# Phase-1 loads issued per batch element instead of per pair, with the load semaphores, the context buffer and the store accounting reworked to match

A Trainium2 kernel in raw Bass, reviewed for correctness before it was run.

## The reference

~~~python
import numpy as np
import jax
import jax.numpy as jnp
def _softmax(x, axis=-1):
    return jax.nn.softmax(x, axis=axis)
def _gelu(x):
    return jax.nn.gelu(x, approximate=True)
def _silu(x):
    return jax.nn.silu(x)
def _sigmoid(x):
    return jax.nn.sigmoid(x)
def _layernorm(x, axis=-1, eps=1e-05):
    m = jnp.mean(x, axis=axis, keepdims=True)
    v = jnp.var(x, axis=axis, keepdims=True)
    return (x - m) / jnp.sqrt(v + eps)
def _scatter_add(tgt, idx, src, axis=0):
    return tgt.at[idx].add(src)
def _segment_sum(src, seg, n):
    return jax.ops.segment_sum(src, seg, n)
kernel_name = 'mk_flamingo_gated_d1_seqx_r4_a5a2f7'
def setup_inputs(seed: int=0):
    np.random.seed(seed)
    _w = jnp.asarray
    def _rec_inputs():
        import jax
        import jax.numpy as jnp
        _rk = jax.random.key(seed)
        x = -0.0002928 + 1 * jax.random.normal(jax.random.fold_in(_rk, 1), (16, 256, 256), jnp.float32)
        _lenS = 256 - jax.random.randint(jax.random.fold_in(_rk, 7), (16,), 0, max(1, 256 // 4) + 1, jnp.int32)
        _lenS2 = 256 - jax.random.randint(jax.random.fold_in(_rk, 8), (16,), 0, max(1, 256 // 4) + 1, jnp.int32)
        _ctx_1024P = jax.random.normal(jax.random.fold_in(_rk, 11), (16, 16, 256), jnp.float32)
        _ctx_1024c = jax.random.dirichlet(jax.random.fold_in(_rk, 511), 0.3 * jnp.ones((16,), jnp.float32), (16, 256))
        _ctx_1024t = jnp.einsum('bsk,bkd->bsd', _ctx_1024c, _ctx_1024P)
        _ctx_1024t = _ctx_1024t * jax.lax.rsqrt(jnp.mean(jnp.square(_ctx_1024t)) + 1e-12) * 0.953939
        ctx_1024 = -1.39393e-06 + 0.999914 * (_ctx_1024t + 0.3 * jax.random.normal(jax.random.fold_in(_rk, 611), (16, 256, 256), jnp.float32))
        _g = jax.random.normal(jax.random.fold_in(_rk, 9001), (2, 1), jnp.float32)
        _g = jnp.sign(_g) * jnp.maximum(jnp.abs(_g), 1.0) + (_g == 0) * 1.0
        g_xattn = _g[0]
        g_ffn = _g[1]
        return (x, ctx_1024, g_xattn, g_ffn)
    x, ctx_1024, g_xattn, g_ffn = _rec_inputs()
    def _L0_xattn_setup():
        import jax, jax.numpy as jnp
        import numpy as np
        B, S, H, NH = (2, 512, 256, 4)
        DH = H // NH
        EPS = 1e-06
        def _parallel_stabilized(qh, kh, vh, ig, fg):
            log_fg = jax.nn.log_sigmoid(fg)
            cs = jnp.cumsum(log_fg, axis=2)
            ltr = jnp.tril(jnp.ones((qh.shape[2], qh.shape[2]), dtype=bool))
            log_fg_mat = jnp.where(ltr, cs - jnp.swapaxes(cs, 2, 3), -jnp.inf)
            log_D = log_fg_mat + jnp.swapaxes(ig, 2, 3)
            max_log_D = jnp.max(log_D, axis=-1, keepdims=True)
            D = jnp.exp(log_D - max_log_D)
            qk = jnp.einsum('bhsd,bhtd->bhst', qh, kh) / jnp.sqrt(jnp.float32(DH))
            C = qk * D
            normalizer = jnp.maximum(jnp.abs(jnp.sum(C, axis=-1, keepdims=True)), jnp.exp(-max_log_D))
            return jnp.einsum('bhst,bhtd->bhsd', C / (normalizer + EPS), vh)
        key = jax.random.key(seed)
        ks = jax.random.split(key, 6)
        q = jax.random.normal(ks[0], (B, S, H), dtype=jnp.float32)
        k = jax.random.normal(ks[1], (B, S, H), dtype=jnp.float32)
        v = jax.random.normal(ks[2], (B, S, H), dtype=jnp.float32)
        igate_kernel = jax.random.normal(ks[3], (3 * H, NH), dtype=jnp.float32) * 0.02
        fgate_kernel = jax.random.normal(ks[4], (3 * H, NH), dtype=jnp.float32) * 0.02
        igate_bias = jax.random.normal(ks[5], (NH,), dtype=jnp.float32) * 0.1
        fgate_bias = jnp.linspace(3.0, 6.0, NH, dtype=jnp.float32)
        outnorm_scale = jnp.ones((H,), dtype=jnp.float32)
        return {'q': q, 'k': k, 'v': v, 'igate_kernel': igate_kernel, 'igate_bias': igate_bias, 'fgate_kernel': fgate_kernel, 'fgate_bias': fgate_bias, 'outnorm_scale': outnorm_scale}
    _L0_xattn_all = _L0_xattn_setup()
    _L0_xattn_in = {k: v for k, v in _L0_xattn_all.items() if k in ('igate_kernel', 'igate_bias', 'fgate_kernel', 'fgate_bias', 'outnorm_scale')}
    del _L0_xattn_all
    def _L0_ffn_setup():
        import jax, jax.numpy as jnp
        import numpy as np
        key = jax.random.key(seed)
        kx, kw = jax.random.split(key)
        x = jax.random.normal(kx, (32, 1024, 256), dtype=jnp.float32)
        weight = jax.random.normal(kw, (256, 256), dtype=jnp.float32) * 0.01
        return {'x': x, 'weight': weight}
    _L0_ffn_all = _L0_ffn_setup()
    _L0_ffn_in = {k: v for k, v in _L0_ffn_all.items() if k in ('weight',)}
    del _L0_ffn_all
    return {'x': x, 'ctx_1024': ctx_1024, 'g_xattn': g_xattn, 'g_ffn': g_ffn, 'L0_xattn_igate_kernel': _L0_xattn_in['igate_kernel'], 'L0_xattn_igate_bias': _L0_xattn_in['igate_bias'], 'L0_xattn_fgate_kernel': _L0_xattn_in['fgate_kernel'], 'L0_xattn_fgate_bias': _L0_xattn_in['fgate_bias'], 'L0_xattn_outnorm_scale': _L0_xattn_in['outnorm_scale'], 'L0_ffn_weight': _L0_ffn_in['weight']}
def reference(x, ctx_1024, g_xattn, g_ffn, L0_xattn_igate_kernel, L0_xattn_igate_bias, L0_xattn_fgate_kernel, L0_xattn_fgate_bias, L0_xattn_outnorm_scale, L0_ffn_weight):
    import jax
    import jax.numpy as jnp
    def _L0_xattn_ref(q, k, v, igate_kernel, igate_bias, fgate_kernel, fgate_bias, outnorm_scale):
        import jax, jax.numpy as jnp
        import numpy as np
        B, S, H, NH = (2, 512, 256, 4)
        DH = H // NH
        EPS = 1e-06
        def _parallel_stabilized(qh, kh, vh, ig, fg):
            log_fg = jax.nn.log_sigmoid(fg)
            cs = jnp.cumsum(log_fg, axis=2)
            ltr = jnp.tril(jnp.ones((qh.shape[2], qh.shape[2]), dtype=bool))
            log_fg_mat = jnp.where(ltr, cs - jnp.swapaxes(cs, 2, 3), -jnp.inf)
            log_D = log_fg_mat + jnp.swapaxes(ig, 2, 3)
            max_log_D = jnp.max(log_D, axis=-1, keepdims=True)
            D = jnp.exp(log_D - max_log_D)
            qk = jnp.einsum('bhsd,bhtd->bhst', qh, kh) / jnp.sqrt(jnp.float32(DH))
            C = qk * D
            normalizer = jnp.maximum(jnp.abs(jnp.sum(C, axis=-1, keepdims=True)), jnp.exp(-max_log_D))
            return jnp.einsum('bhst,bhtd->bhsd', C / (normalizer + EPS), vh)
        Bq, Sq, Hq = q.shape
        x = jnp.concatenate([q, k, v], axis=-1)
        ig = x @ igate_kernel + igate_bias
        fg = x @ fgate_kernel + fgate_bias
        ig = jnp.transpose(ig, (0, 2, 1))[..., None]
        fg = jnp.transpose(fg, (0, 2, 1))[..., None]
        qh = jnp.transpose(q.reshape(Bq, Sq, NH, DH), (0, 2, 1, 3))
        kh = jnp.transpose(k.reshape(Bq, Sq, NH, DH), (0, 2, 1, 3))
        vh = jnp.transpose(v.reshape(Bq, Sq, NH, DH), (0, 2, 1, 3))
        h = _parallel_stabilized(qh, kh, vh, ig, fg)
        mean = jnp.mean(h, axis=-1, keepdims=True)
        var = jnp.mean((h - mean) ** 2, axis=-1, keepdims=True)
        h_norm = (h - mean) * jax.lax.rsqrt(var + 1e-05)
        h_norm = h_norm * outnorm_scale.reshape(1, NH, 1, DH)
        out = jnp.transpose(h_norm, (0, 2, 1, 3)).reshape(Bq, Sq, Hq)
        return out
    def _L0_ffn_ref(x, weight):
        import jax, jax.numpy as jnp
        import numpy as np
        b_weight = jnp.sign(weight)
        return jnp.einsum('bsi,oi->bso', x, b_weight)
    x = x + jnp.tanh(g_xattn[0]) * _L0_xattn_ref(_layernorm(x, axis=-1), ctx_1024, ctx_1024, L0_xattn_igate_kernel, L0_xattn_igate_bias, L0_xattn_fgate_kernel, L0_xattn_fgate_bias, L0_xattn_outnorm_scale)
    x = x + jnp.tanh(g_ffn[0]) * _L0_ffn_ref(_layernorm(x, axis=-1), L0_ffn_weight)
    return x
_drawn_inputs = setup_inputs
def setup_inputs(seed=0):
    import zlib
    import numpy as np
    out = dict(_drawn_inputs(seed))
    spreads = {'L0_xattn_outnorm_scale': (1.0, 0.2)}
    factors = {}
    for name, (base, spread) in spreads.items():
        noise = np.random.default_rng([zlib.crc32(name.encode()), seed]).standard_normal(out[name].shape)
        drawn = base * np.exp(spread * noise) if base else spread * noise
        out[name] = jnp.asarray(drawn.astype(out[name].dtype))
    for name, factor in factors.items():
        out[name] = (out[name] * factor).astype(out[name].dtype)
    return out
~~~

## The kernel before

This version passed the check below.

~~~python
import math
from contextlib import ExitStack
import concourse.bass as bass
from concourse import mybir
def build(nc, x, ctx, g_xattn, g_ffn, igate_kernel, igate_bias, fgate_kernel, fgate_bias,
          outnorm_scale, ffn_weight, out):
    fp32 = mybir.dt.float32
    ALU = mybir.AluOpType
    ACT = mybir.ActivationFunctionType
    AX = mybir.AxisListType
    P = 128
    B, S, H = x.shape
    NH = igate_bias.shape[0]
    DH = H // NH
    NBLK = S // P
    NCH = H // P
    ROWS = B * NH
    VW = DH + 1
    NG = 3 * NH
    LN_EPS = 1e-5
    EPS = 1e-6
    SCALE = math.sqrt(DH)
    SLOTS1 = 4
    DW = S + P
    x_v = x.rearrange("(q j) (k p) d -> q p j k d", j=2, p=P)
    ctx_v = ctx.rearrange("(q j) (k p) d -> q p j k d", j=2, p=P)
    out_v = out.rearrange("b (k p) d -> b p k d", p=P)
    NPAIR = B // 2
    es = ExitStack()
    with es:
        def sb(name, shape, dt=fp32):
            return es.enter_context(nc.sbuf_tensor(name, shape, dt))
        def pb(name, shape):
            return es.enter_context(nc.psum_tensor(name, shape, fp32))
        def sem(name):
            return es.enter_context(nc.semaphore(name))
        X = sb("X", [P, B, NBLK, H])
        V1 = sb("V1", [P, B, NBLK, NH, VW])
        QKT = sb("QKT", [P, B, 2, NCH, S])
        qkt = [sb(f"qkt{u}", [P, 2, NCH, S]) for u in range(SLOTS1)]
        ctx_in = [sb(f"ctx_in{p}", [P, 2, NBLK, H]) for p in range(2)]
        xn = [sb(f"xn{u}", [P, NBLK, H])[:] for u in range(2)]
        ident = sb("ident", [P, P])
        wi = sb("wi", [P, 3 * NCH, NH])
        wf = sb("wf", [P, 3 * NCH, NH])
        wg = sb("wg", [P, 2 * NCH, NG])
        gbias = sb("gbias", [P, 2 * NH])
        gates_in = sb("gates_in", [P, 2])
        tanh_g = sb("tanh_g", [P, 2])
        scale_in = sb("scale_in", [P, H])
        scale_g = sb("scale_g", [P, H])
        w_in = sb("w_in", [P, NCH, H])
        w_pos = sb("w_pos", [P, NCH, H])
        w_neg = sb("w_neg", [P, NCH, H])
        sgnT = sb("sgnT", [P, NCH, H])
        stats = [sb(f"stats{u}", [P, NBLK, 6]) for u in range(2)]
        mv = [sb(f"mv{u}", [P, NBLK, 2]) for u in range(2)]
        veps = [sb(f"veps{u}", [P, NBLK]) for u in range(2)]
        rstd = [sb(f"rstd{u}", [P, NBLK]) for u in range(2)]
        half_neg = sb("half_neg", [P, NBLK * NH])
        G = sb("G", [P, B, NBLK, NG])
        gi = sb("gi", [P, NBLK, ROWS])
        gf = sb("gf", [P, NBLK, ROWS])
        gabs = sb("gabs", [P, NBLK, ROWS])
        gexp = sb("gexp", [P, NBLK, ROWS])
        gln = sb("gln", [P, NBLK, ROWS])
        logf = sb("logf", [P, NBLK, ROWS])
        zeros = sb("zeros", [ROWS, S])
        cs = sb("cs", [ROWS, S])
        a_row = sb("a_row", [ROWS, S])
        m_row = sb("m_row", [ROWS, S])
        maxd_row = sb("maxd_row", [ROWS, S])
        a_col = sb("a_col", [P, NBLK, ROWS])
        floor_col = sb("floor_col", [P, NBLK, ROWS])
        m_all = [qkt[2 + u][:].rearrange("p w c s -> p (w c) s") for u in range(2)]
        D = [sb(f"D{u}", [P, NH, DW]) for u in range(2)]
        C = [sb(f"C{u}", [P, NH, DW]) for u in range(2)]
        sq, hn, hsc = (ctx_in[i // 2][:, i % 2].rearrange("p k (h d) -> p (k h) d", d=DH) for i in range(3))
        x2T = ctx_in[1][:, 1]
        ssq = sb("ssq", [P, NBLK * NH])[:]
        nrm_a = sb("nrm_a", [P, NBLK * NH])
        nrm_b = sb("nrm_b", [P, NBLK * NH])
        nrm_c = sb("nrm_c", [P, NBLK * NH])
        nrm_d = sb("nrm_d", [P, NBLK * NH])
        var_n = sb("var_n", [P, NBLK * NH])
        zed = sb("zed", [P, NBLK * NH])
        hrs = sb("hrs", [P, NBLK * NH])
        m_dram = nc.dram_tensor("m_scratch", [ROWS, S], fp32, kind="Internal").ap()
        bank_n = [pb(f"bank_n{u}", [P, NBLK, 512]) for u in range(2)]
        bank_a = [pb(f"bank_a{u}", [P, 512]) for u in range(2)]
        bank_x = pb("bank_x", [P, 512])[:]
        bank_f = pb("bank_f", [P, 512])[:]
        ps_q = [bank_n[u][:, 0, :] for u in range(2)]
        ps_c = [bank_n[u][:, 1, :] for u in range(2)]
        ps_g = [bank_a[u][:, 0:NBLK * NG].rearrange("p (k g) -> p k g", k=NBLK) for u in range(2)]
        ps_irow = bank_x[0:ROWS, 0:S]
        ps_frow = bank_f[0:ROWS, 0:S]
        ps_cols = bank_n[0][:, 0, 0:2 * NBLK * ROWS].rearrange("p (w k r) -> p w k r", w=2, k=NBLK)
        ps_w = bank_n[1][:, 0, :]
        ps_num = [bank_n[u][:, :, 0:NH * VW].rearrange("p k (h v) -> p k h v", h=NH) for u in range(2)]
        ps_qk = bank_a
        ps_x = bank_x
        ps_f = bank_f
        consts_in = sem("consts_in")
        x_in = [sem(f"x_in{p}") for p in range(2)]
        c_in = [sem(f"c_in{p}") for p in range(2)]
        ident_zeroed, ident_ready, ones_ready, half_ready = sem("ident_zeroed"), sem("ident_ready"), sem("ones_ready"), sem("half_ready")
        zeros_ready = sem("zeros_ready")
        wg_mean0, wg_ready = sem("wg_mean0"), sem("wg_ready")
        tanh_done, scale_done = sem("tanh_done"), sem("scale_done")
        stats_done, mv_done, veps_done, rstd_done, xn_done = sem("stats_done"), sem("mv_done"), sem("veps_done"), sem("rstd_done"), sem("xn_done")
        qT_done, cT_done, qT_copied, cT_copied = sem("qT_done"), sem("cT_done"), sem("qT_copied"), sem("cT_copied")
        gates_done, gates_copied, v_done = sem("gates_done"), sem("gates_copied"), sem("v_done")
        qkt_saved = [sem(f"qkt_saved{u}") for u in range(SLOTS1)]
        w_split, w_sign, w_turned, w_copied = sem("w_split"), sem("w_sign"), sem("w_turned"), sem("w_copied")
        gi_done, gf_done, gabs_done, gexp_done, gln_done, logf_done = (sem("gi_done"), sem("gf_done"), sem("gabs_done"),
                                                                     sem("gexp_done"), sem("gln_done"), sem("logf_done"))
        irow_done, frow_done, cs_done, a_done, m_done, maxd_done = (sem("irow_done"), sem("frow_done"), sem("cs_done"),
                                                                  sem("a_done"), sem("m_done"), sem("maxd_done"))
        cols_done, cols_copied, m_saved = sem("cols_done"), sem("cols_copied"), sem("m_saved")
        qkt_in = [sem(f"qkt_in{u}") for u in range(2)]
        m_in = [sem(f"m_in{u}") for u in range(2)]
        d_done, mask_done, qk_done, c_done, num_done = sem("d_done"), sem("mask_done"), sem("qk_done"), sem("c_done"), sem("num_done")
        sq_done, ssq_done, na_done, nb_done, nc_done, nd_done = (sem("sq_done"), sem("ssq_done"), sem("na_done"),
                                                               sem("nb_done"), sem("nc_done"), sem("nd_done"))
        varn_done, zed_done, hrs_done, hn_done, hsc_done, x2_done = (sem("varn_done"), sem("zed_done"), sem("hrs_done"),
                                                                   sem("hn_done"), sem("hsc_done"), sem("x2_done"))
        stats2_done, mv2_done, veps2_done, rstd2_done, xn2_done = (sem("stats2_done"), sem("mv2_done"), sem("veps2_done"),
                                                                 sem("rstd2_done"), sem("xn2_done"))
        x2T_done, x2T_copied, ffn_done, out_done = sem("x2T_done"), sem("x2T_copied"), sem("ffn_done"), sem("out_done")
        stored = [sem(f"stored{u}") for u in range(2)]
        held = {e: sem(f"held_{e}") for e in ("SP", "Pool", "DVE")}
        N_CONST_LOADS = 8
        def need(eng, s, count):
            if not (isinstance(count, int) and count <= 0):
                eng.wait_ge(s, count)
        def hold(eng, s, count):
            if isinstance(count, int):
                need(eng, s, count)
            else:
                eng.wait_ge(s, count).then_inc(held[eng.engine.name], 1)
        block = es.enter_context(nc.Block())
        LAST2 = B + 3
        @block.sync
        def _(sp):
            def load_pair(p, q, turn):
                if not (isinstance(turn, int) and turn == 0):
                    hold(sp, x_in[p], 16 * turn)
                    hold(sp, c_in[p], 16 * turn)
                    hold(sp, v_done, 4 * turn - 2 + 2 * p)
                sp.dma_start(X[:, bass.ds(2 * q, 2)], x_v[q]).then_inc(x_in[p], 16)
                sp.dma_start(ctx_in[p][:], ctx_v[q]).then_inc(c_in[p], 16)
            def save_qkt(n, u):
                hold(sp, qT_copied, n + 1)
                hold(sp, cT_copied, n + 1)
                sp.dma_start(QKT[:, n], qkt[u][:]).then_inc(qkt_saved[u], 16)
            load_pair(0, 0, 0)
            sp.dma_start(wi[:], igate_kernel.rearrange("(c p) h -> p c h", p=P)).then_inc(consts_in, 16)
            sp.dma_start(wf[:], fgate_kernel.rearrange("(c p) h -> p c h", p=P)).then_inc(consts_in, 16)
            sp.dma_start(gbias[:, 0:NH], igate_bias.partition_broadcast(P)).then_inc(consts_in, 16)
            sp.dma_start(gbias[:, NH:2 * NH], fgate_bias.partition_broadcast(P)).then_inc(consts_in, 16)
            sp.dma_start(gates_in[:, 0:1], g_xattn.partition_broadcast(P)).then_inc(consts_in, 16)
            sp.dma_start(gates_in[:, 1:2], g_ffn.partition_broadcast(P)).then_inc(consts_in, 16)
            sp.dma_start(scale_in[:], outnorm_scale.partition_broadcast(P)).then_inc(consts_in, 16)
            sp.dma_start(w_in[:], ffn_weight.rearrange("(c p) i -> p c i", p=P)).then_inc(consts_in, 16)
            load_pair(1, 1, 0)
            with sp.Fori(0, B // 4 - 1) as turn:
                for p in range(2):
                    save_qkt(4 * turn + 2 * p, 2 * p)
                    save_qkt(4 * turn + 2 * p + 1, 2 * p + 1)
                    load_pair(p, 2 * turn + 2 + p, turn + 1)
            for u in range(SLOTS1):
                save_qkt(B - 4 + u, u)
            sp.wait_ge(m_done, 1)
            sp.dma_start(m_dram, m_row[:]).then_inc(m_saved, 16)
            sp.wait_ge(m_saved, 16)
            for u in range(SLOTS1):
                sp.wait_ge(qkt_saved[u], 16 * (B // 4))
            sp.wait_ge(gates_done, B)
            def load2(n, u, turn):
                hold(sp, qk_done, 4 * (n - 1))
                hold(sp, d_done, 4 * (n - 1))
                if not (isinstance(turn, int) and turn == 0):
                    hold(sp, qkt_in[u], 16 * turn)
                    hold(sp, m_in[u], 16 * turn)
                sp.dma_start(m_all[u], m_dram[bass.ds(NH * n, NH), :].rearrange("h s -> (h s)").partition_broadcast(P)
                             ).then_inc(m_in[u], 16)
                sp.dma_start(qkt[u][:], QKT[:, n]).then_inc(qkt_in[u], 16)
            def store(n, u, turn):
                hold(sp, out_done, n + 1)
                if not (isinstance(turn, int) and turn == 0):
                    hold(sp, stored[u], 16 * turn)
                sp.dma_start(out_v[n], X[:, n]).then_inc(stored[u], 16)
            for n in range(4):
                load2(n, n % 2, n // 2)
            with sp.Fori(0, (B - 4) // 2) as turn:
                for u in range(2):
                    load2(2 * turn + 4 + u, u, turn + 2)
                    store(2 * turn + u, u, turn)
            for n in range(B - 4, B):
                store(n, n % 2, n // 2)
            for u in range(2):
                sp.wait_ge(stored[u], 16 * (B // 2))
        @block.gpsimd
        def _(pool):
            nc.gpsimd.memset(ident[:], 0.0).then_inc(ident_zeroed, 1)
            nc.gpsimd.memset(half_neg[:], -0.5).then_inc(half_ready, 1)
            nc.gpsimd.memset(V1[:, :, :, :, DH:VW].rearrange("p b k h o -> p (b k h) o"), 1.0).then_inc(ones_ready, 1)
            nc.gpsimd.memset(zeros[:], 0.0).then_inc(zeros_ready, 1)
            pool.wait_ge(ident_zeroed, 1)
            nc.gpsimd.affine_select(out=ident[:], in_=ident[:], compare_op=ALU.not_equal, fill=1.0, base=0,
                                    pattern=[[-1, P]], channel_multiplier=1).then_inc(ident_ready, 1)
            pool.wait_ge(half_ready, 1)
            def rsqrt1(n, u):
                pool.wait_ge(mv_done, 2 * n + 2)
                hold(pool, rstd_done, n - 1)
                nc.gpsimd.tensor_scalar(veps[u % 2][:], mv[u % 2][:, :, 1], LN_EPS, None, ALU.add).then_inc(veps_done, 1)
                pool.wait_ge(veps_done, n + 1)
                need(pool, xn_done, 2 * (n - 1))
                nc.gpsimd.tensor_tensor(rstd[u % 2][:], veps[u % 2][:], half_neg[:, 0:NBLK], ALU.pow).then_inc(rstd_done, 1)
            def centre_v(n, u):
                pool.wait_ge(gates_copied, n + 1)
                mean = G[:, n, :, 2 * NH:NG]
                last = None
                for k in range(NBLK):
                    last = nc.gpsimd.tensor_tensor(
                        V1[:, n, k, :, 0:DH],
                        ctx_in[u // 2][:, u % 2, k, :].rearrange("p (h d) -> p h d", h=NH),
                        mean[:, k, :].unsqueeze(2).to_broadcast([P, NH, DH]), ALU.add)
                last.then_inc(v_done, 1)
            for n in range(SLOTS1):
                rsqrt1(n, n)
                if n >= 2:
                    centre_v(n - 2, n - 2)
            with pool.Fori(1, B // SLOTS1) as turn:
                for u in range(SLOTS1):
                    rsqrt1(SLOTS1 * turn + u, u)
                    centre_v(SLOTS1 * turn + u - 2, (u - 2) % SLOTS1)
            for n in range(B - 2, B):
                centre_v(n, n % SLOTS1)
            def mask(n, u):
                for h in range(NH):
                    hold(pool, d_done, 4 * n + h + 1)
                    diag = D[u][:, h, :].rearrange("p (c s) -> p c s", s=P)[:, 0:3:2, :]
                    nc.gpsimd.affine_select(out=diag, in_=diag, compare_op=ALU.is_ge, fill=0.0, base=0,
                                            pattern=[[0, 2], [1, P]], channel_multiplier=-1).then_inc(mask_done, 1)
            def head_rsqrt(n):
                pool.wait_ge(nb_done, n + 1)
                hold(pool, nd_done, n)
                nc.gpsimd.tensor_scalar(nrm_c[:], nrm_b[:], SCALE * EPS, math.sqrt(LN_EPS), ALU.add, ALU.mult
                                        ).then_inc(nc_done, 1)
                pool.wait_ge(ssq_done, n + 1)
                hold(pool, zed_done, n)
                nc.gpsimd.tensor_scalar(var_n[:], ssq, 1.0 / DH, None, ALU.mult).then_inc(varn_done, 1)
                pool.wait_ge(nc_done, n + 1)
                nc.gpsimd.tensor_tensor(nrm_d[:], nrm_c[:], nrm_c[:], ALU.mult).then_inc(nd_done, 1)
                pool.wait_ge(varn_done, n + 1)
                pool.wait_ge(nd_done, n + 1)
                need(pool, hrs_done, n)
                nc.gpsimd.tensor_tensor(zed[:], var_n[:], nrm_d[:], ALU.add).then_inc(zed_done, 1)
                pool.wait_ge(zed_done, n + 1)
                need(pool, hn_done, n)
                nc.gpsimd.tensor_tensor(hrs[:], zed[:], half_neg[:], ALU.pow).then_inc(hrs_done, 1)
            def residual(n):
                pool.wait_ge(hn_done, n + 1)
                need(pool, x2_done, n)
                nc.gpsimd.tensor_tensor(hsc.rearrange("p (k h) d -> p k (h d)", k=NBLK),
                                        hn.rearrange("p (k h) d -> p k (h d)", k=NBLK),
                                        scale_g[:].unsqueeze(1).to_broadcast([P, NBLK, H]), ALU.mult).then_inc(hsc_done, 1)
                pool.wait_ge(hsc_done, n + 1)
                nc.gpsimd.tensor_tensor(X[:, n], hsc.rearrange("p (k h) d -> p k (h d)", k=NBLK), X[:, n], ALU.add
                                        ).then_inc(x2_done, 1)
            def rsqrt2(n, u):
                pool.wait_ge(mv2_done, 2 * n + 2)
                hold(pool, rstd2_done, n - 1)
                nc.gpsimd.tensor_scalar(veps[u][:], mv[u][:, :, 1], LN_EPS, None, ALU.add).then_inc(veps2_done, 1)
                pool.wait_ge(veps2_done, n + 1)
                need(pool, xn2_done, 2 * (n - 1))
                nc.gpsimd.tensor_tensor(rstd[u][:], veps[u][:], half_neg[:, 0:NBLK], ALU.pow).then_inc(rstd2_done, 1)
            def step(n, u, first, last):
                if first <= 0 <= last:
                    pass
                if 1 in range(first, last + 1):
                    head_rsqrt(n - 1)
                if 2 in range(first, last + 1):
                    rsqrt2(n - 2, u)
                if 1 in range(first, last + 1):
                    residual(n - 1)
                if -1 in range(first, last + 1):
                    mask(n + 1, 1 - u)
            pool.wait_ge(scale_done, 1)
            mask(0, 0)
            for n in range(0, 3):
                step(n, n % 2, -1, n)
            with pool.Fori(1, (B - 2) // 2) as turn:
                for v in range(2):
                    step(2 * turn + 1 + v, (1 + v) % 2, -1, 3)
            for n in range(B - 1, LAST2):
                step(n, n % 2, n - B + 1, 3)
        @block.vector
        def _(dve):
            def ln_stats(xrow, u, done_stats, done_mv, n, stats_freed, mv_freed):
                need(dve, stats_freed[0], stats_freed[1])
                for k in range(NBLK):
                    nc.vector.bn_stats(stats[u][:, k, :], xrow[:, k, :]).then_inc(done_stats, 1)
                need(dve, mv_freed[0], mv_freed[1])
                for k in range(NBLK):
                    hold(dve, done_stats, 2 * n + 1 + k)
                    nc.vector.bn_aggr(mv[u][:, k, :], stats[u][:, k, :]).then_inc(done_mv, 1)
            def stats1(n, u):
                ln_stats(X[:, n], u % 2, stats_done, mv_done, n, (mv_done, 2 * (n - 1)), (xn_done, 2 * (n - 1)))
            def norm1(n, u):
                dve.wait_ge(rstd_done, n + 1)
                need(dve, qT_done, n - 1)
                for k in range(NBLK):
                    nc.vector.tensor_scalar(xn[u % 2][:, k, :], X[:, n, k, :], mv[u % 2][:, k, 0:1], rstd[u % 2][:, k:k + 1],
                                            ALU.subtract, ALU.mult).then_inc(xn_done, 1)
            dve.wait_ge(x_in[0], 16)
            stats1(0, 0)
            dve.wait_ge(consts_in, 16 * N_CONST_LOADS)
            nc.vector.memset(wg[:, :, 2 * NH:NG], 0.0).then_inc(wg_mean0, 1)
            dve.wait_ge(wg_mean0, 1)
            for c in range(NCH):
                for j in range(P // DH):
                    h = c * (P // DH) + j
                    nc.vector.memset(wg[j * DH:(j + 1) * DH, NCH + c, 2 * NH + h:2 * NH + h + 1], -1.0 / DH).then_inc(wg_ready, 1)
            for w, o in ((wi, 0), (wf, NH)):
                nc.vector.tensor_copy(wg[:, 0:NCH, o:o + NH], w[:, 0:NCH, :]).then_inc(wg_ready, 1)
                nc.vector.tensor_tensor(wg[:, NCH:2 * NCH, o:o + NH], w[:, NCH:2 * NCH, :], w[:, 2 * NCH:3 * NCH, :],
                                        ALU.add).then_inc(wg_ready, 1)
            dve.wait_ge(tanh_done, 1)
            nc.vector.tensor_scalar(scale_g[:], scale_in[:], tanh_g[:, 0:1], None, ALU.mult).then_inc(scale_done, 1)
            for n in range(1, SLOTS1):
                dve.wait_ge(x_in[n // 2], 16)
                stats1(n, n)
                norm1(n - 1, n - 1)
            with dve.Fori(1, B // SLOTS1) as turn:
                for u in range(SLOTS1):
                    n = SLOTS1 * turn + u
                    if u % 2 == 0:
                        dve.wait_ge(x_in[u // 2], 16 * (turn + 1))
                    stats1(n, u)
                    norm1(n - 1, (u - 1) % SLOTS1)
            norm1(B - 1, SLOTS1 - 1)
            nc.vector.tensor_scalar(w_pos[:], w_in[:], 0.0, None, ALU.is_gt).then_inc(w_split, 1)
            nc.vector.tensor_scalar(w_neg[:], w_in[:], 0.0, None, ALU.is_lt).then_inc(w_split, 1)
            dve.wait_ge(w_split, 2)
            nc.vector.tensor_tensor(w_pos[:], w_pos[:], w_neg[:], ALU.subtract).then_inc(w_sign, 1)
            dve.wait_ge(gates_copied, B)
            def gate_cols(o):
                return G[:, :, :, o:o + NH].rearrange("p b k h -> p k b h")
            for dst, o, done in ((gf, NH, gf_done), (gi, 0, gi_done)):
                for k in range(NBLK):
                    nc.vector.tensor_tensor(dst[:, k, :].rearrange("p (b h) -> p b h", b=B), G[:, :, k, o:o + NH],
                                            gbias[:, o:o + NH].unsqueeze(1).to_broadcast([P, B, NH]), ALU.add).then_inc(done, 1)
            dve.wait_ge(gln_done, 1)
            nc.vector.scalar_tensor_tensor(logf[:], gf[:], 0.0, gln[:], ALU.min, ALU.subtract).then_inc(logf_done, 1)
            dve.wait_ge(frow_done, 2)
            dve.wait_ge(zeros_ready, 1)
            nc.vector.tensor_tensor_scan(cs[:], ps_frow, zeros[:], 0.0, ALU.add, ALU.add).then_inc(cs_done, 1)
            dve.wait_ge(irow_done, 2)
            dve.wait_ge(cs_done, 1)
            nc.vector.tensor_tensor(a_row[:], ps_irow, cs[:], ALU.subtract).then_inc(a_done, 1)
            dve.wait_ge(a_done, 1)
            nc.vector.tensor_tensor_scan(m_row[:], a_row[:], a_row[:], -3.0e38, ALU.max, ALU.max).then_inc(m_done, 1)
            dve.wait_ge(m_done, 1)
            nc.vector.tensor_tensor(maxd_row[:], cs[:], m_row[:], ALU.add).then_inc(maxd_done, 1)
            def decay(n, u, h):
                dve.wait_ge(qk_done, 4 * n + h + 1)
                dve.wait_ge(mask_done, 4 * n + h + 1)
                need(dve, num_done, n - 1)
                nc.vector.tensor_tensor(C[u][:, h, :], ps_qk[h % 2][:, 0:DW], D[u][:, h, :], ALU.mult).then_inc(c_done, 1)
            def head_sums(n, u):
                dve.wait_ge(sq_done, n + 1)
                need(dve, varn_done, n)
                nc.vector.tensor_reduce(ssq, sq, AX.X, ALU.add).then_inc(ssq_done, 1)
                need(dve, nb_done, n)
                sums = ps_num[u][:, :, :, DH]
                nc.vector.scalar_tensor_tensor(nrm_a[:].rearrange("p (k h) -> p k h", k=NBLK), sums, -1.0,
                                               floor_col[:, :, bass.ds(NH * n, NH)], ALU.mult, ALU.max).then_inc(na_done, 1)
                dve.wait_ge(na_done, n + 1)
                need(dve, nc_done, n)
                nc.vector.tensor_tensor(nrm_b[:].rearrange("p (k h) -> p k h", k=NBLK), sums,
                                        nrm_a[:].rearrange("p (k h) -> p k h", k=NBLK), ALU.max).then_inc(nb_done, 1)
            def head_norm(n, u):
                dve.wait_ge(hrs_done, n + 1)
                need(dve, hsc_done, n)
                nc.vector.tensor_tensor(hn.rearrange("p (k h) d -> p k h d", k=NBLK), ps_num[u][:, :, :, 0:DH],
                                        hrs[:].rearrange("p (k h) -> p k h", k=NBLK).unsqueeze(3).to_broadcast([P, NBLK, NH, DH]),
                                        ALU.mult).then_inc(hn_done, 1)
            def stats2(n, u):
                dve.wait_ge(x2_done, n + 1)
                ln_stats(X[:, n], u, stats2_done, mv2_done, n, (mv2_done, 2 * (n - 1)), (xn2_done, 2 * (n - 1)))
            def norm2(n, u):
                dve.wait_ge(rstd2_done, n + 1)
                need(dve, x2T_done, n - 1)
                for k in range(NBLK):
                    nc.vector.tensor_scalar(xn[u][:, k, :], X[:, n, k, :], mv[u][:, k, 0:1], rstd[u][:, k:k + 1],
                                            ALU.subtract, ALU.mult).then_inc(xn2_done, 1)
            def final(n):
                dve.wait_ge(ffn_done, n + 1)
                dve.wait_ge(x2_done, n + 1)
                nc.vector.scalar_tensor_tensor(X[:, n].rearrange("p k d -> p (k d)"), ps_f, tanh_g[:, 1:2],
                                               X[:, n].rearrange("p k d -> p (k d)"),
                                               ALU.mult, ALU.add).then_inc(out_done, 1)
            def step(n, u, first, last):
                live = range(first, last + 1)
                if 2 in live:
                    stats2(n - 2, u)
                if 0 in live:
                    decay(n, u, 0)
                    decay(n, u, 1)
                if 1 in live:
                    head_sums(n - 1, 1 - u)
                if 0 in live:
                    decay(n, u, 2)
                if 2 in live:
                    norm2(n - 2, u)
                if 0 in live:
                    decay(n, u, 3)
                if 1 in live:
                    head_norm(n - 1, 1 - u)
                if 3 in live:
                    final(n - 3)
            for n in range(0, 3):
                step(n, n % 2, 0, n)
            with dve.Fori(1, (B - 2) // 2) as turn:
                for v in range(2):
                    step(2 * turn + 1 + v, (1 + v) % 2, 0, 3)
            for n in range(B - 1, LAST2):
                step(n, n % 2, n - B + 1, 3)
        @block.scalar
        def _(act):
            act.wait_ge(consts_in, 16 * N_CONST_LOADS)
            nc.scalar.activation(tanh_g[:], gates_in[:], ACT.Tanh).then_inc(tanh_done, 1)
            def copy_qkt(n, u, turn):
                need(act, qkt_saved[u], 16 * turn)
                act.wait_ge(cT_done, n + 1)
                nc.scalar.copy(qkt[u][:, 1].rearrange("p c s -> p (c s)"), ps_c[u % 2]).then_inc(cT_copied, 1)
                act.wait_ge(qT_done, n + 1)
                nc.scalar.copy(qkt[u][:, 0].rearrange("p c s -> p (c s)"), ps_q[u % 2]).then_inc(qT_copied, 1)
            def copy_gates(n, u):
                act.wait_ge(gates_done, n + 1)
                nc.scalar.copy(G[:, n], ps_g[u % 2]).then_inc(gates_copied, 1)
            for n in range(SLOTS1):
                copy_qkt(n, n, 0)
                if n:
                    copy_gates(n - 1, n - 1)
            with act.Fori(1, B // SLOTS1) as turn:
                for u in range(SLOTS1):
                    n = SLOTS1 * turn + u
                    copy_qkt(n, u, turn)
                    copy_gates(n - 1, (u - 1) % SLOTS1)
            copy_gates(B - 1, SLOTS1 - 1)
            act.wait_ge(gf_done, NBLK)
            nc.scalar.activation(gabs[:], gf[:], ACT.Abs).then_inc(gabs_done, 1)
            act.wait_ge(gabs_done, 1)
            nc.scalar.activation(gexp[:], gabs[:], ACT.Exp, scale=-1.0).then_inc(gexp_done, 1)
            act.wait_ge(gexp_done, 1)
            nc.scalar.activation(gln[:], gexp[:], ACT.Ln, bias=1.0).then_inc(gln_done, 1)
            act.wait_ge(w_turned, 4)
            nc.scalar.copy(sgnT[:].rearrange("p c o -> p (c o)"), ps_w).then_inc(w_copied, 1)
            act.wait_ge(cols_done, 4)
            nc.scalar.copy(a_col[:], ps_cols[:, 0]).then_inc(cols_copied, 1)
            nc.scalar.activation(floor_col[:], ps_cols[:, 1], ACT.Exp, bias=math.log(SCALE), scale=-1.0).then_inc(cols_copied, 1)
            act.wait_ge(cols_copied, 2)
            def decays(n, u, turn):
                act.wait_ge(m_in[u], 16 * (turn + 1))
                for h in range(NH):
                    need(act, c_done, 4 * (n - 2) + h + 1)
                    nc.scalar.activation(D[u][:, h, 0:S], m_all[u][:, h, :], ACT.Exp,
                                         bias=a_col[:, 0, bass.ds(NH * n + h, 1)], scale=-1.0)
                    nc.scalar.activation(D[u][:, h, S:DW], m_all[u][:, h, P:S], ACT.Exp,
                                         bias=a_col[:, 1, bass.ds(NH * n + h, 1)], scale=-1.0).then_inc(d_done, 1)
            def squares(n, u):
                act.wait_ge(num_done, n + 1)
                need(act, ssq_done, n)
                nc.scalar.activation(sq.rearrange("p (k h) d -> p k h d", k=NBLK), ps_num[u][:, :, :, 0:DH],
                                     ACT.Square).then_inc(sq_done, 1)
            def copy_x2T(n):
                act.wait_ge(x2T_done, n + 1)
                need(act, ffn_done, n)
                nc.scalar.copy(x2T.rearrange("p c s -> p (c s)"), ps_x).then_inc(x2T_copied, 1)
            def step(n, u, first, last, turn):
                live = range(first, last + 1)
                if 3 in live:
                    copy_x2T(n - 3)
                if 1 in live:
                    squares(n - 1, 1 - u)
                if -1 in live:
                    decays(n + 1, 1 - u, turn)
            decays(0, 0, 0)
            for n in range(0, 3):
                step(n, n % 2, -1, n, (n + 1) // 2)
            with act.Fori(1, (B - 2) // 2) as turn:
                for v in range(2):
                    step(2 * turn + 1 + v, (1 + v) % 2, -1, 3, turn + 1)
            for n in range(B - 1, LAST2):
                step(n, n % 2, n - B + 1, 3, (n + 1) // 2)
        @block.tensor
        def _(pe):
            def turn_tile(dst, src, k_count, done):
                for c in range(NCH):
                    for k in range(k_count):
                        last = nc.tensor.transpose(dst[:, c * S + k * P:c * S + (k + 1) * P], src[:, k, c * P:(c + 1) * P], ident[:])
                last.then_inc(done, 1)
            pe.wait_ge(ident_ready, 1)
            pe.wait_ge(wg_ready, 2 * NCH + 4)
            def turn1(n, u):
                need(pe, cT_copied, n - 1)
                turn_tile(ps_c[u % 2], ctx_in[u // 2][:, u % 2], NBLK, cT_done)
                pe.wait_ge(xn_done, 2 * n + 2)
                need(pe, qT_copied, n - 1)
                turn_tile(ps_q[u % 2], xn[u % 2], NBLK, qT_done)
            def gates(n, u):
                pe.wait_ge(cT_copied, n + 1)
                pe.wait_ge(qT_copied, n + 1)
                need(pe, gates_copied, n - 1)
                for k in range(NBLK):
                    for c in range(2 * NCH):
                        last = nc.tensor.matmul(ps_g[u % 2][:, k, :], qkt[u][:, c // NCH, c % NCH, k * P:(k + 1) * P], wg[:, c, :],
                                                start=(c == 0), stop=(c == 2 * NCH - 1))
                last.then_inc(gates_done, 1)
            for n in range(SLOTS1):
                if n % 2 == 0:
                    pe.wait_ge(c_in[n // 2], 16)
                turn1(n, n)
                if n:
                    gates(n - 1, n - 1)
            with pe.Fori(1, B // SLOTS1) as turn:
                for u in range(SLOTS1):
                    n = SLOTS1 * turn + u
                    if u % 2 == 0:
                        pe.wait_ge(c_in[u // 2], 16 * (turn + 1))
                    turn1(n, u)
                    gates(n - 1, (u - 1) % SLOTS1)
            gates(B - 1, SLOTS1 - 1)
            pe.wait_ge(gi_done, NBLK)
            for k in range(NBLK):
                nc.tensor.transpose(ps_irow[:, k * P:(k + 1) * P], gi[:, k, :], ident[:]).then_inc(irow_done, 1)
            pe.wait_ge(logf_done, 1)
            for k in range(NBLK):
                nc.tensor.transpose(ps_frow[:, k * P:(k + 1) * P], logf[:, k, :], ident[:]).then_inc(frow_done, 1)
            pe.wait_ge(w_sign, 1)
            pe.wait_ge(qT_copied, B)
            for c in range(NCH):
                for k in range(NCH):
                    nc.tensor.transpose(ps_w[:, c * H + k * P:c * H + (k + 1) * P], w_pos[:, k, c * P:(c + 1) * P],
                                        ident[:]).then_inc(w_turned, 1)
            pe.wait_ge(a_done, 1)
            for k in range(NBLK):
                nc.tensor.transpose(ps_cols[:, 0, k, :], a_row[:, k * P:(k + 1) * P], ident[0:ROWS, 0:ROWS]).then_inc(cols_done, 1)
            pe.wait_ge(maxd_done, 1)
            for k in range(NBLK):
                nc.tensor.transpose(ps_cols[:, 1, k, :], maxd_row[:, k * P:(k + 1) * P], ident[0:ROWS, 0:ROWS]).then_inc(cols_done, 1)
            pe.wait_ge(gates_copied, B)
            pe.wait_ge(cols_copied, 2)
            pe.wait_ge(w_copied, 1)
            pe.wait_ge(v_done, B)
            def scores(n, u, h):
                need(pe, c_done, 4 * n + h - 1)
                r = slice((h % 2) * DH, (h % 2 + 1) * DH)
                nc.tensor.matmul(ps_qk[h % 2][:, 0:S], qkt[u][r, 1, h // 2, 0:P], qkt[u][r, 0, h // 2, 0:S], start=True, stop=True)
                nc.tensor.matmul(ps_qk[h % 2][:, S:DW], qkt[u][r, 1, h // 2, P:S], qkt[u][r, 0, h // 2, P:S],
                                 start=True, stop=True).then_inc(qk_done, 1)
            def values(n, u, h):
                pe.wait_ge(c_done, 4 * n + h + 1)
                nc.tensor.matmul(ps_num[u][:, 0, h, :], C[u][:, h, 0:P], V1[:, n, 0, h, :], start=True, stop=True)
                nc.tensor.matmul(ps_num[u][:, 1, h, :], C[u][:, h, P:S], V1[:, n, 0, h, :], start=True, stop=False)
                last = nc.tensor.matmul(ps_num[u][:, 1, h, :], C[u][:, h, S:DW], V1[:, n, 1, h, :], start=False, stop=True)
                if h == NH - 1:
                    last.then_inc(num_done, 1)
            def turn2(n, u):
                pe.wait_ge(xn2_done, 2 * n + 2)
                need(pe, x2T_copied, n)
                turn_tile(ps_x, xn[u], NBLK, x2T_done)
            def ffn(n):
                pe.wait_ge(x2T_copied, n + 1)
                need(pe, out_done, n)
                for k in range(NBLK):
                    for c in range(NCH):
                        last = nc.tensor.matmul(ps_f[:, k * H:(k + 1) * H], x2T[:, c, k * P:(k + 1) * P], sgnT[:, c, :],
                                                start=(c == 0), stop=(c == NCH - 1))
                last.then_inc(ffn_done, 1)
            def step(n, u, first, last, turn):
                live = range(first, last + 1)
                if 0 in live:
                    pe.wait_ge(qkt_in[u], 16 * (turn + 1))
                    scores(n, u, 0)
                    scores(n, u, 1)
                if 3 in live:
                    ffn(n - 3)
                if 0 in live:
                    scores(n, u, 2)
                    scores(n, u, 3)
                    need(pe, hn_done, n - 1)
                    for h in range(NH):
                        values(n, u, h)
                if 2 in live:
                    turn2(n - 2, u)
            for n in range(0, 3):
                step(n, n % 2, 0, n, n // 2)
            with pe.Fori(1, (B - 2) // 2) as turn:
                step(2 * turn + 1, 1, 0, 3, turn)
                step(2 * turn + 2, 0, 0, 3, turn + 1)
            for n in range(B - 1, LAST2):
                step(n, n % 2, n - B + 1, 3, n // 2)
_INS = ["x", "ctx_1024", "g_xattn", "g_ffn", "L0_xattn_igate_kernel", "L0_xattn_igate_bias", "L0_xattn_fgate_kernel",
        "L0_xattn_fgate_bias", "L0_xattn_outnorm_scale", "L0_ffn_weight"]
def kernel(**inputs):
    import numpy as np
    import concourse.bacc as bacc
    from concourse.bass_utils import run_bass_kernel_spmd
    nc = bacc.Bacc("TRN2", target_bir_lowering=False, num_devices=1)
    arrays, args = {}, []
    for name in _INS:
        a = np.ascontiguousarray(inputs[name])
        arrays[f"in_{name}"] = a
        args.append(nc.dram_tensor(f"in_{name}", a.shape, mybir.dt.from_np(a.dtype), kind="ExternalInput").ap())
    x = inputs["x"]
    args.append(nc.dram_tensor("out", x.shape, mybir.dt.from_np(np.dtype("float32")), kind="ExternalOutput").ap())
    build(nc, *args)
    r = run_bass_kernel_spmd(nc, [arrays], core_ids=[0])
    return r.results[0]["out"]
~~~

## The change

The loads of `x` and `ctx` are split from two-element transfers into single-element ones, each slot with its own semaphore, so that the first element's compute can start sooner and later slots refill as soon as they are free. `x` has a resident place for every element, so its load no longer waits for the context slot. The constants are interleaved with the first loads in rough order of need. The output stores now share one semaphore that is waited on once at the end, which removes the store-to-store waits.

~~~diff
--- before.py
+++ after.py
@@ -21,12 +21,11 @@
     EPS = 1e-6
     SCALE = math.sqrt(DH)
     SLOTS1 = 4
     DW = S + P
-    x_v = x.rearrange("(q j) (k p) d -> q p j k d", j=2, p=P)
-    ctx_v = ctx.rearrange("(q j) (k p) d -> q p j k d", j=2, p=P)
+    x_v = x.rearrange("b (k p) d -> b p k d", p=P)
+    ctx_v = ctx.rearrange("b (k p) d -> b p k d", p=P)
     out_v = out.rearrange("b (k p) d -> b p k d", p=P)
-    NPAIR = B // 2
     es = ExitStack()
     with es:
         def sb(name, shape, dt=fp32):
             return es.enter_context(nc.sbuf_tensor(name, shape, dt))
@@ -37,9 +36,9 @@
         X = sb("X", [P, B, NBLK, H])
         V1 = sb("V1", [P, B, NBLK, NH, VW])
         QKT = sb("QKT", [P, B, 2, NCH, S])
         qkt = [sb(f"qkt{u}", [P, 2, NCH, S]) for u in range(SLOTS1)]
-        ctx_in = [sb(f"ctx_in{p}", [P, 2, NBLK, H]) for p in range(2)]
+        ctx_in = sb("ctx_in", [P, SLOTS1, NBLK, H])
         xn = [sb(f"xn{u}", [P, NBLK, H])[:] for u in range(2)]
         ident = sb("ident", [P, P])
         wi = sb("wi", [P, 3 * NCH, NH])
         wf = sb("wf", [P, 3 * NCH, NH])
@@ -74,10 +73,10 @@
         floor_col = sb("floor_col", [P, NBLK, ROWS])
         m_all = [qkt[2 + u][:].rearrange("p w c s -> p (w c) s") for u in range(2)]
         D = [sb(f"D{u}", [P, NH, DW]) for u in range(2)]
         C = [sb(f"C{u}", [P, NH, DW]) for u in range(2)]
-        sq, hn, hsc = (ctx_in[i // 2][:, i % 2].rearrange("p k (h d) -> p (k h) d", d=DH) for i in range(3))
-        x2T = ctx_in[1][:, 1]
+        sq, hn, hsc = (ctx_in[:, i].rearrange("p k (h d) -> p (k h) d", d=DH) for i in range(3))
+        x2T = ctx_in[:, 3]
         ssq = sb("ssq", [P, NBLK * NH])[:]
         nrm_a = sb("nrm_a", [P, NBLK * NH])
         nrm_b = sb("nrm_b", [P, NBLK * NH])
         nrm_c = sb("nrm_c", [P, NBLK * NH])
@@ -101,10 +100,10 @@
         ps_qk = bank_a
         ps_x = bank_x
         ps_f = bank_f
         consts_in = sem("consts_in")
-        x_in = [sem(f"x_in{p}") for p in range(2)]
-        c_in = [sem(f"c_in{p}") for p in range(2)]
+        x_in = [sem(f"x_in{u}") for u in range(SLOTS1)]
+        c_in = [sem(f"c_in{u}") for u in range(SLOTS1)]
         ident_zeroed, ident_ready, ones_ready, half_ready = sem("ident_zeroed"), sem("ident_ready"), sem("ones_ready"), sem("half_ready")
         zeros_ready = sem("zeros_ready")
         wg_mean0, wg_ready = sem("wg_mean0"), sem("wg_ready")
         tanh_done, scale_done = sem("tanh_done"), sem("scale_done")
@@ -127,9 +126,9 @@
                                                                    sem("hn_done"), sem("hsc_done"), sem("x2_done"))
         stats2_done, mv2_done, veps2_done, rstd2_done, xn2_done = (sem("stats2_done"), sem("mv2_done"), sem("veps2_done"),
                                                                  sem("rstd2_done"), sem("xn2_done"))
         x2T_done, x2T_copied, ffn_done, out_done = sem("x2T_done"), sem("x2T_copied"), sem("ffn_done"), sem("out_done")
-        stored = [sem(f"stored{u}") for u in range(2)]
+        stored = sem("stored")
         held = {e: sem(f"held_{e}") for e in ("SP", "Pool", "DVE")}
         N_CONST_LOADS = 8
         def need(eng, s, count):
             if not (isinstance(count, int) and count <= 0):
@@ -142,36 +141,43 @@
         block = es.enter_context(nc.Block())
         LAST2 = B + 3
         @block.sync
         def _(sp):
-            def load_pair(p, q, turn):
-                if not (isinstance(turn, int) and turn == 0):
-                    hold(sp, x_in[p], 16 * turn)
-                    hold(sp, c_in[p], 16 * turn)
-                    hold(sp, v_done, 4 * turn - 2 + 2 * p)
-                sp.dma_start(X[:, bass.ds(2 * q, 2)], x_v[q]).then_inc(x_in[p], 16)
-                sp.dma_start(ctx_in[p][:], ctx_v[q]).then_inc(c_in[p], 16)
+            def load_x(n, u, turn):
+                if turn is not None:
+                    hold(sp, x_in[u], 16 * turn)
+                sp.dma_start(X[:, n], x_v[n]).then_inc(x_in[u], 16)
+            def load_ctx(n, u, turn):
+                if turn is not None:
+                    hold(sp, c_in[u], 16 * turn)
+                    hold(sp, v_done, n - 3)
+                sp.dma_start(ctx_in[:, u], ctx_v[n]).then_inc(c_in[u], 16)
             def save_qkt(n, u):
                 hold(sp, qT_copied, n + 1)
                 hold(sp, cT_copied, n + 1)
                 sp.dma_start(QKT[:, n], qkt[u][:]).then_inc(qkt_saved[u], 16)
-            load_pair(0, 0, 0)
+            load_x(0, 0, None)
             sp.dma_start(wi[:], igate_kernel.rearrange("(c p) h -> p c h", p=P)).then_inc(consts_in, 16)
             sp.dma_start(wf[:], fgate_kernel.rearrange("(c p) h -> p c h", p=P)).then_inc(consts_in, 16)
+            load_ctx(0, 0, None)
+            sp.dma_start(gates_in[:, 0:1], g_xattn.partition_broadcast(P)).then_inc(consts_in, 16)
+            sp.dma_start(gates_in[:, 1:2], g_ffn.partition_broadcast(P)).then_inc(consts_in, 16)
+            load_x(1, 1, None)
+            load_ctx(1, 1, None)
+            sp.dma_start(scale_in[:], outnorm_scale.partition_broadcast(P)).then_inc(consts_in, 16)
             sp.dma_start(gbias[:, 0:NH], igate_bias.partition_broadcast(P)).then_inc(consts_in, 16)
             sp.dma_start(gbias[:, NH:2 * NH], fgate_bias.partition_broadcast(P)).then_inc(consts_in, 16)
-            sp.dma_start(gates_in[:, 0:1], g_xattn.partition_broadcast(P)).then_inc(consts_in, 16)
-            sp.dma_start(gates_in[:, 1:2], g_ffn.partition_broadcast(P)).then_inc(consts_in, 16)
-            sp.dma_start(scale_in[:], outnorm_scale.partition_broadcast(P)).then_inc(consts_in, 16)
+            for n in range(2, SLOTS1):
+                load_x(n, n, None)
+                load_ctx(n, n, None)
             sp.dma_start(w_in[:], ffn_weight.rearrange("(c p) i -> p c i", p=P)).then_inc(consts_in, 16)
-            load_pair(1, 1, 0)
-            with sp.Fori(0, B // 4 - 1) as turn:
-                for p in range(2):
-                    save_qkt(4 * turn + 2 * p, 2 * p)
-                    save_qkt(4 * turn + 2 * p + 1, 2 * p + 1)
-                    load_pair(p, 2 * turn + 2 + p, turn + 1)
+            with sp.Fori(1, B // SLOTS1) as turn:
+                for u in range(SLOTS1):
+                    load_x(SLOTS1 * turn + u, u, turn)
+                    save_qkt(SLOTS1 * (turn - 1) + u, u)
+                    load_ctx(SLOTS1 * turn + u, u, turn)
             for u in range(SLOTS1):
-                save_qkt(B - 4 + u, u)
+                save_qkt(B - SLOTS1 + u, u)
             sp.wait_ge(m_done, 1)
             sp.dma_start(m_dram, m_row[:]).then_inc(m_saved, 16)
             sp.wait_ge(m_saved, 16)
             for u in range(SLOTS1):
@@ -185,23 +191,20 @@
                     hold(sp, m_in[u], 16 * turn)
                 sp.dma_start(m_all[u], m_dram[bass.ds(NH * n, NH), :].rearrange("h s -> (h s)").partition_broadcast(P)
                              ).then_inc(m_in[u], 16)
                 sp.dma_start(qkt[u][:], QKT[:, n]).then_inc(qkt_in[u], 16)
-            def store(n, u, turn):
+            def store(n):
                 hold(sp, out_done, n + 1)
-                if not (isinstance(turn, int) and turn == 0):
-                    hold(sp, stored[u], 16 * turn)
-                sp.dma_start(out_v[n], X[:, n]).then_inc(stored[u], 16)
+                sp.dma_start(out_v[n], X[:, n]).then_inc(stored, 16)
             for n in range(4):
                 load2(n, n % 2, n // 2)
             with sp.Fori(0, (B - 4) // 2) as turn:
                 for u in range(2):
                     load2(2 * turn + 4 + u, u, turn + 2)
-                    store(2 * turn + u, u, turn)
+                    store(2 * turn + u)
             for n in range(B - 4, B):
-                store(n, n % 2, n // 2)
-            for u in range(2):
-                sp.wait_ge(stored[u], 16 * (B // 2))
+                store(n)
+            sp.wait_ge(stored, 16 * B)
         @block.gpsimd
         def _(pool):
             nc.gpsimd.memset(ident[:], 0.0).then_inc(ident_zeroed, 1)
             nc.gpsimd.memset(half_neg[:], -0.5).then_inc(half_ready, 1)
@@ -224,9 +227,9 @@
                 last = None
                 for k in range(NBLK):
                     last = nc.gpsimd.tensor_tensor(
                         V1[:, n, k, :, 0:DH],
-                        ctx_in[u // 2][:, u % 2, k, :].rearrange("p (h d) -> p h d", h=NH),
+                        ctx_in[:, u, k, :].rearrange("p (h d) -> p h d", h=NH),
                         mean[:, k, :].unsqueeze(2).to_broadcast([P, NH, DH]), ALU.add)
                 last.then_inc(v_done, 1)
             for n in range(SLOTS1):
                 rsqrt1(n, n)
@@ -330,16 +333,15 @@
                                         ALU.add).then_inc(wg_ready, 1)
             dve.wait_ge(tanh_done, 1)
             nc.vector.tensor_scalar(scale_g[:], scale_in[:], tanh_g[:, 0:1], None, ALU.mult).then_inc(scale_done, 1)
             for n in range(1, SLOTS1):
-                dve.wait_ge(x_in[n // 2], 16)
+                dve.wait_ge(x_in[n], 16)
                 stats1(n, n)
                 norm1(n - 1, n - 1)
             with dve.Fori(1, B // SLOTS1) as turn:
                 for u in range(SLOTS1):
                     n = SLOTS1 * turn + u
-                    if u % 2 == 0:
-                        dve.wait_ge(x_in[u // 2], 16 * (turn + 1))
+                    dve.wait_ge(x_in[u], 16 * (turn + 1))
                     stats1(n, u)
                     norm1(n - 1, (u - 1) % SLOTS1)
             norm1(B - 1, SLOTS1 - 1)
             nc.vector.tensor_scalar(w_pos[:], w_in[:], 0.0, None, ALU.is_gt).then_inc(w_split, 1)
@@ -507,9 +509,9 @@
             pe.wait_ge(ident_ready, 1)
             pe.wait_ge(wg_ready, 2 * NCH + 4)
             def turn1(n, u):
                 need(pe, cT_copied, n - 1)
-                turn_tile(ps_c[u % 2], ctx_in[u // 2][:, u % 2], NBLK, cT_done)
+                turn_tile(ps_c[u % 2], ctx_in[:, u], NBLK, cT_done)
                 pe.wait_ge(xn_done, 2 * n + 2)
                 need(pe, qT_copied, n - 1)
                 turn_tile(ps_q[u % 2], xn[u % 2], NBLK, qT_done)
             def gates(n, u):
@@ -521,18 +523,16 @@
                         last = nc.tensor.matmul(ps_g[u % 2][:, k, :], qkt[u][:, c // NCH, c % NCH, k * P:(k + 1) * P], wg[:, c, :],
                                                 start=(c == 0), stop=(c == 2 * NCH - 1))
                 last.then_inc(gates_done, 1)
             for n in range(SLOTS1):
-                if n % 2 == 0:
-                    pe.wait_ge(c_in[n // 2], 16)
+                pe.wait_ge(c_in[n], 16)
                 turn1(n, n)
                 if n:
                     gates(n - 1, n - 1)
             with pe.Fori(1, B // SLOTS1) as turn:
                 for u in range(SLOTS1):
                     n = SLOTS1 * turn + u
-                    if u % 2 == 0:
-                        pe.wait_ge(c_in[u // 2], 16 * (turn + 1))
+                    pe.wait_ge(c_in[u], 16 * (turn + 1))
                     turn1(n, u)
                     gates(n - 1, (u - 1) % SLOTS1)
             gates(B - 1, SLOTS1 - 1)
             pe.wait_ge(gi_done, NBLK)
~~~

## The check

The check is the build for the chip, then a run in the instruction-level simulator with its race detector on. The run must end, and the outputs must be finite and agree with the reference within bounds. The ways it can end:

A. it passes
B. a data race: two accesses to the same memory (SBUF, PSUM or DRAM) that nothing orders, a PSUM bank conflict among them
C. a semaphore race: a wait that different increments can meet, or an increment or clear that is not ordered with a wait and can change what the wait sees
D. deadlock or hang: instructions wait on each other for ever, whether the build finds the cycle, the simulator stops, or the run times out
E. NaN or inf turns up in an output or on the way
F. wrong values: finite, but they differ from the reference by more than the check allows
G. a read of memory that was never written or still holds another tile's data, or an access out of bounds
H. the build refuses the kernel: no space, an operand or instruction that the hardware rules do not allow, or a check of the builder such as low-precision accumulation
I. the chip stops the program with an error

## The review, before the run

The riskiest change is the reuse of context slots. `ctx_in[:, u]` is written by the SP DMA and read by PE (`turn1`) and Pool (`centre_v`). `load_ctx(n, u, turn)` holds `v_done` at `n - 3`, and `centre_v(n-4)` makes the count n-3, so Pool has finished with the old occupant. PE's read is covered too. `centre_v` waits on `gates_copied`, ACT raises that after `gates_done`, and PE raises `gates_done` after its transposes of that element. Pool's read of the new data follows the same chain back to PE's wait on `c_in`.

**Load counts.** Slot u carries elements u, u+4, u+8 and u+12.
- Before trip `turn`, exactly `turn` loads have used `x_in[u]` and `c_in[u]`, so the holds on `16 * turn` are exact.
- DVE and PE wait for `16 * (turn + 1)`, at most 64.
- Each of these semaphores has one DMA in flight, so partial increments of two transfers cannot mix.
- `load_x(4)` can be issued before DVE reaches its wait for 16 on `x_in[0]`. The hold means the first 16 had already landed, so an overshoot is harmless.

**X.** `X[:, n]` has its own place per element and no earlier user, so dropping the `v_done` hold from the `x` load opens no write-after-read hazard. DVE now waits for every element, where before it waited only on even u.

**Deadlock, traced on SP.** Trip `turn` runs `load_x(n)`, `save_qkt(n-4)`, `load_ctx(n)`.
- `load_ctx(n)` needs `centre_v(n-4)`. Pool reaches it after `rsqrt1(n-2)`, which needs x(n-2), already loaded.
- It also needs `copy_gates(n-4)`, which ACT runs after `copy_qkt(n-3)`. That needs ctx(n-3), loaded one step or more earlier, and the save of n-7, already issued.
- `norm1(n-3)` follows `stats1(n-2)` on DVE, and that `x` is loaded.
- For n=7: `centre_v(3)` needs `rsqrt1(5)`, with x5 issued at u=1. It also needs `copy_qkt(4)`, with ctx4 issued and element 0 saved at u=0. Nothing waits on a later SP instruction.

**Constants.** wi, wf, two gates, scale, two biases and `w_in` make 8 loads, matching `N_CONST_LOADS`. The first four `load_x` and `load_ctx` calls pass `None` and do not wait, so `w_in` last in line cannot block.

**Saves.** The loop covers `SLOTS1 * (turn - 1) + u` = 0..11 and the tail covers 12..15. Each `qkt_saved[u]` reaches 64, which is what SP waits for before phase 2.

**Stores.** This is the place that deserves the least trust: up to 16 DMAs share `stored`, and the hold between them is gone. The only wait is `sp.wait_ge(stored, 16 * B)`, 256, which equals the sum of all increments. No subset can meet it. `consts_in` already uses this pattern with eight loads. The Trainium skill's DMA page warns about intermediate thresholds when transfers share a semaphore, and there are none here. The stores read `X[:, n]` after `out_done` n+1; nothing rewrites that slice, and the destinations are disjoint.

**Phase-2 aliases.** `sq`, `hn`, `hsc` and `x2T` are slots 0..3 of the merged tensor, the same division as before. PE's `pe.wait_ge(v_done, B)` comes before all of phase 2's values, so every phase-1 reader is finished. All 16 ctx loads have landed by then as well.

**Shapes and build.** `x_v[n]` and `ctx_v[n]` are [128, 2, 256], matching `X[:, n]` and `ctx_in[:, u]`. Dynamic `out_v[n]` and `X[:, n]` were already used in DMAs. The removed `NPAIR` had no user. SBUF use is unchanged, and there are three more semaphores on fewer than ninety. Indices stay within 0..15.

**PSUM and numerics.** Banks, matmul start flags, PSUM waits and arithmetic are untouched. No new uninitialised read appears.

Chances: A 0.92, B 0.02, C 0.02, D 0.01, E 0.003, F 0.007, G 0.005, H 0.01, I 0.005.

Forecast: A

## The result

The version passed the check.

## Which parts matter

Each of these was run through the same check:

- the change without its part at lines 78 to 131 (from `sq, hn, hsc = (ctx_in[i // 2][:, i % 2].rearrange("p k (h d) -> p (k h`) of the kernel before: was refused by the build ("ValueError: Input dims and shape must have the same length. input_dims = [["p"], ["k"], ["h", "d"]], input_shape = [4, 256] /   line 622, in kernel: build(nc, *args) /   line 77, in build: sq, hn, hsc = (ctx_in[i // 2][:, i % 2].rearrange("p k (h d) -> p (k h) d", d=DH) for i in range(3))")
- the change without its part at lines 146 to 173 (from `def load_pair(p, q, turn):`) of the kernel before: was refused by the build ("AssertionError: in_.size() = 65536, out.size() = 131072 in_.shape = (128, 2, 256), out.shape = (128, 2, 2, 256) /   line 615, in kernel: build(nc, *args) /   line 143, in build: @block.sync")

## Why

The passing run decides that this version builds, ends and agrees with the reference. The orderings below are read from the code.

**Context slot reuse.** `ctx_in[:, u]` is refilled for element n by a load that first does `hold(sp, v_done, n - 3)`.
- `centre_v` raises `v_done` once per element, in order, so n - 3 means element n - 4, the slot's previous occupant, is finished on Pool.
- That also covers PE. `centre_v` waits on `gates_copied`, which follows `gates_done`, which PE raises only after that element's transposes.
- A bound of n - 4 could leave Pool reading the slot while the DMA writes it; a bound of n would block for ever. In Pool's code `centre_v(n-1)` comes after `rsqrt1(n+1)`, whose `x` SP issues only after `load_ctx(n)`. Neither slip was run.

**One load in flight per semaphore.** Slot u carries four elements, so `x_in[u]` and `c_in[u]` end at 64. The holds on `16 * turn` require every earlier load of the slot to have landed before the next is issued. DVE and PE wait for `16 * (turn + 1)`, which needs the new load in full.
- For n of 5 or more, `load_x(n)` follows `save_qkt(n-5)`. That save's hold on `qT_copied` implies `norm1(n-5)` has run, and `norm1(n-5)` follows DVE's wait for `x` of element n - 4, the slot's previous one.
- Only `load_x(4)` can raise its semaphore before DVE's matching earlier wait. By then the first 16 have landed, so the wait still means what it should.

**Every element is waited for.** Before, one wait at even u covered a pair. The new `dve.wait_ge(x_in[u], 16 * (turn + 1))` and its PE twin run at every u. Keeping the even-only test would leave odd elements read with nothing ordering them after their load (not run).

**The order within an SP trip.** `load_x`, `save_qkt`, `load_ctx` does not block. `load_ctx(n)` needs `centre_v(n-4)`, which needs `x` up to n - 2, `ctx` up to n - 3 and the save of n - 7. All of these stand earlier in SP's code.

**Stores.** The stores share `stored` with no hold between them. The single wait is `sp.wait_ge(stored, 16 * B)`, that is 256, the sum of all sixteen increments, so no subset meets it. A threshold in the middle would not tell which store had landed.

**Constants.** Eight loads still raise `consts_in`, matching `N_CONST_LOADS`. The loads mixed in among them pass `None` and hold nothing.

**What the left-out runs show.** Both were refused by the build. Without lines 78 to 131, the old `ctx_in[i // 2][:, i % 2]` indexes the merged tensor's partition axis and yields `input_shape = [4, 256]`. Without lines 146 to 173, the old pair load meets the single-element view: `in_.size() = 65536, out.size() = 131072`. They show that the aliases must change with the buffer, and the loads with the DRAM views. They test no semaphore count and no ordering.

**Not settled.** No run tightened or loosened a hold, and none kept the old consumer waits. No timing is printed, so an earlier start of the first element is not shown.

## On a chip

The pass does not show that the split loads are faster on a chip, and no timing is printed. The code's final store wait of 256 is its largest semaphore threshold, where 128 was the most before; the simulator accepted it, and nothing shown states the largest count a semaphore holds on the chip. The end-only wait itself fits the Trainium skill's page "DMA: Bandwidth & Descriptors", by which only the full increments show that the data has landed.

## The review in hindsight

The forecast was right. The deciding step was the context slot: the review matched "holds `v_done` at `n - 3`" to `centre_v(n-4)`, then followed `gates_copied` and `gates_done` back to cover PE's read as well. That closes both readers with one hold.

The trace of `load_ctx(n)` against Pool, ACT, DVE and SP's own saves closed the deadlock question with element numbers, including a worked n=7. For the stores, the review compared 256 with the sum of all increments instead of stopping at the removed hold.

It raised the overshoot of `load_x(4)` and answered it correctly from the hold. It did not add that, for later elements, `save_qkt` already puts the load after DVE's earlier wait.

One small gap: it did not remark that 256 is a higher threshold than any in the earlier version. The simulator accepted it.

## What to carry to other kernels

When a paired transfer is split, change the view, the load and every consumer's wait together, and a reshaped buffer together with its aliases. The build caught mismatched shapes in both left-out runs, but those runs say nothing of the waits, so recount them by hand. For each reused slot, turn the hold's count into the element it proves finished and check every reader of that slot. Where transfers in flight share a semaphore, check that every wait on it is for the sum of all their increments; the DMA skill page warns that a smaller threshold can pass before an earlier transfer has landed.
